# Output tail of the last token group: its four rows shared among VectorE, ScalarE and GpSimd, with one store per row

A Trainium2 kernel in raw Bass, reviewed for correctness before it was run.

## The reference

~~~python
import numpy as np
import jax
import jax.numpy as jnp
def _softmax(x, axis=-1):
    return jax.nn.softmax(x, axis=axis)
def _gelu(x):
    return jax.nn.gelu(x, approximate=True)
def _silu(x):
    return jax.nn.silu(x)
def _sigmoid(x):
    return jax.nn.sigmoid(x)
def _layernorm(x, axis=-1, eps=1e-05):
    m = jnp.mean(x, axis=axis, keepdims=True)
    v = jnp.var(x, axis=axis, keepdims=True)
    return (x - m) / jnp.sqrt(v + eps)
def _scatter_add(tgt, idx, src, axis=0):
    return tgt.at[idx].add(src)
def _segment_sum(src, seg, n):
    return jax.ops.segment_sum(src, seg, n)
kernel_name = 'mk_adaln_ffn_d1_seqx_r8_eb8bde'
def setup_inputs(seed: int=0):
    np.random.seed(seed)
    _w = jnp.asarray
    def _rec_inputs():
        import jax
        import jax.numpy as jnp
        _rk = jax.random.key(seed)
        x = -1.394e-06 + 0.9999 * jax.random.normal(jax.random.fold_in(_rk, 1), (128, 32, 256), jnp.float32)
        _lenS = 32 - jax.random.randint(jax.random.fold_in(_rk, 7), (128,), 0, max(1, 32 // 4) + 1, jnp.int32)
        _lenS2 = 32 - jax.random.randint(jax.random.fold_in(_rk, 8), (128,), 0, max(1, 32 // 4) + 1, jnp.int32)
        cond_2048 = -0.00499425 + 1.0058 * jax.random.normal(jax.random.fold_in(_rk, 11), (128, 256), jnp.float32)
        return (x, cond_2048)
    x, cond_2048 = _rec_inputs()
    def _L0_cond_setup():
        import jax, jax.numpy as jnp
        import numpy as np
        B, T, D = (16, 128, 256)
        key = jax.random.key(seed)
        k0, k1, k2, k3 = jax.random.split(key, 4)
        scale = 1.0 / np.sqrt(D)
        return {'initial_state': jax.random.normal(k0, (B, D), jnp.float32), 'inputs': jax.random.normal(k1, (B, T, D), jnp.float32), 'W_ih': jax.random.normal(k2, (D, 3 * D), jnp.float32) * scale, 'W_hh': jax.random.normal(k3, (D, 3 * D), jnp.float32) * scale, 'b_ih': jnp.zeros((3 * D,), jnp.float32), 'b_hh': jnp.zeros((3 * D,), jnp.float32)}
    _L0_cond_all = _L0_cond_setup()
    _L0_cond_in = {k: v for k, v in _L0_cond_all.items() if k in ('W_ih', 'W_hh', 'b_ih', 'b_hh')}
    del _L0_cond_all
    def _L0_ffn_setup():
        import jax, jax.numpy as jnp
        import numpy as np
        GROUP_SIZE = 64
        def ternary_quant(w_fp32, g=GROUP_SIZE):
            w = w_fp32.astype(jnp.bfloat16)
            w_g = w.reshape(-1, g)
            scale = jnp.clip(jnp.mean(jnp.abs(w_g), axis=-1, keepdims=True), 1e-08, None)
            q = jnp.clip(jnp.round(w_g / scale), -1, 1)
            w_hat = (q * scale).reshape(w.shape)
            return w + jax.lax.stop_gradient(w_hat - w)
        def rms_norm(x):
            eps = jnp.finfo(x.dtype).eps.astype(jnp.float32)
            xf = x.astype(jnp.float32)
            inv = jax.lax.rsqrt(jnp.mean(xf * xf, axis=-1, keepdims=True) + eps)
            return (xf * inv).astype(x.dtype)
        key = jax.random.key(seed)
        k1, k2, k3 = jax.random.split(key, 3)
        B, S, D = (2, 256, 256)
        H = 4 * D
        x = jax.random.normal(k1, (B, S, D), dtype=jnp.float32).astype(jnp.bfloat16)
        w_gate_up = jax.random.normal(k2, (2 * H, D), dtype=jnp.float32) * 0.02
        w_proj = jax.random.normal(k3, (D, H), dtype=jnp.float32) * 0.02
        return {'x': x, 'w_gate_up': w_gate_up, 'w_proj': w_proj}
    _L0_ffn_all = _L0_ffn_setup()
    _L0_ffn_in = {k: v for k, v in _L0_ffn_all.items() if k in ('w_gate_up', 'w_proj')}
    del _L0_ffn_all
    return {'x': x, 'cond_2048': cond_2048, 'L0_cond_W_ih': _L0_cond_in['W_ih'], 'L0_cond_W_hh': _L0_cond_in['W_hh'], 'L0_cond_b_ih': _L0_cond_in['b_ih'], 'L0_cond_b_hh': _L0_cond_in['b_hh'], 'L0_ffn_w_gate_up': _L0_ffn_in['w_gate_up'], 'L0_ffn_w_proj': _L0_ffn_in['w_proj']}
def reference(x, cond_2048, L0_cond_W_ih, L0_cond_W_hh, L0_cond_b_ih, L0_cond_b_hh, L0_ffn_w_gate_up, L0_ffn_w_proj):
    import jax
    import jax.numpy as jnp
    def _L0_cond_ref(initial_state, inputs, W_ih, W_hh, b_ih, b_hh):
        import jax, jax.numpy as jnp
        import numpy as np
        B, T, D = (16, 128, 256)
        def cell(h, x):
            gi = x @ W_ih + b_ih
            gh = h @ W_hh + b_hh
            i_r, i_z, i_n = jnp.split(gi, 3, axis=-1)
            h_r, h_z, h_n = jnp.split(gh, 3, axis=-1)
            r = jax.nn.sigmoid(i_r + h_r)
            z = jax.nn.sigmoid(i_z + h_z)
            n = jnp.tanh(i_n + r * h_n)
            h_new = (1.0 - z) * n + z * h
            return (h_new, h_new)
        xs = jnp.swapaxes(inputs, 0, 1)
        _, hs = jax.lax.scan(cell, initial_state, xs)
        return jnp.swapaxes(hs, 0, 1)
    def _L0_ffn_ref(x, w_gate_up, w_proj):
        import jax, jax.numpy as jnp
        import numpy as np
        GROUP_SIZE = 64
        def ternary_quant(w_fp32, g=GROUP_SIZE):
            w = w_fp32.astype(jnp.bfloat16)
            w_g = w.reshape(-1, g)
            scale = jnp.clip(jnp.mean(jnp.abs(w_g), axis=-1, keepdims=True), 1e-08, None)
            q = jnp.clip(jnp.round(w_g / scale), -1, 1)
            w_hat = (q * scale).reshape(w.shape)
            return w + jax.lax.stop_gradient(w_hat - w)
        def rms_norm(x):
            eps = jnp.finfo(x.dtype).eps.astype(jnp.float32)
            xf = x.astype(jnp.float32)
            inv = jax.lax.rsqrt(jnp.mean(xf * xf, axis=-1, keepdims=True) + eps)
            return (xf * inv).astype(x.dtype)
        wq_gu = ternary_quant(w_gate_up)
        gu = jnp.einsum('bsd,hd->bsh', x, wq_gu)
        gate, up = jnp.split(gu, 2, axis=-1)
        h = jax.nn.silu(gate) * up
        hn = rms_norm(h)
        wq_p = ternary_quant(w_proj)
        return jnp.einsum('bsh,dh->bsd', hn, wq_p)
    x = x + _L0_ffn_ref(_L0_cond_ref(cond_2048, x, L0_cond_W_ih, L0_cond_W_hh, L0_cond_b_ih, L0_cond_b_hh), L0_ffn_w_gate_up, L0_ffn_w_proj)
    return x
_drawn_inputs = setup_inputs
def setup_inputs(seed=0):
    import zlib
    import numpy as np
    out = dict(_drawn_inputs(seed))
    spreads = {'L0_cond_b_ih': (0.0, 0.1), 'L0_cond_b_hh': (0.0, 0.1)}
    factors = {}
    for name, (base, spread) in spreads.items():
        noise = np.random.default_rng([zlib.crc32(name.encode()), seed]).standard_normal(out[name].shape)
        drawn = base * np.exp(spread * noise) if base else spread * noise
        out[name] = jnp.asarray(drawn.astype(out[name].dtype))
    for name, factor in factors.items():
        out[name] = (out[name] * factor).astype(out[name].dtype)
    return out
~~~

## The kernel before

This version passed the check below.

Parts that the change does not touch are left out, as marked.

~~~python
from contextlib import ExitStack
import concourse.bass as bass
from concourse import mybir
ALU = mybir.AluOpType
ACT = mybir.ActivationFunctionType
F32 = mybir.dt.float32
F32R = mybir.dt.float32r
BF16 = mybir.dt.bfloat16
P = 128
KD = 2
GS = 4
QG = 64
EPS = 2.0 ** -23
RING = 4
LEAD = 8
SR = 12
XR = 24
PE_BEFORE = [["C6", "G0", "in", "C7", "U0", "G1", "S", "n"], ["G2", "U2", "in", "D0"],
             ["G4", "U4", "in", "D2"], ["G6", "U6", "in", "G7", "D4", "U7"]]
PE_AFTER = [["U1"], ["n", "G3", "U3", "D1"], ["n", "G5", "U5", "D3"], ["n", "D5"]]
PE_ONSET = [["G0", "in", "U0"], ["n", "G1", "U1"]]
PE_SECOND = [["G2", "U2", "in", "D0"], ["n", "G3", "D1", "U3"]]
PE_THIRD = [["G4", "U4", "in", "D2"], ["n", "G5", "D3", "U5"]]
PE_FIRST = [["G6", "U6", "in", "G7", "U7"], ["n", "D4", "D5"]]
PE_LAST = [["G6", "U6", "G7", "D4", "U7"], ["D5"]]
PE_ALONE = ["G0", "U0", "C6", "G1", "U1", "G2", "C7", "U2", "S", "G3", "U3", "G4", "D0", "D1", "U4", "D2", "G5",
            "U5", "D3", "G6", "U6", "D4", "G7", "U7", "D5"]
PE_END = ["G0", "C6", "U0", "G1", "U1", "C7", "G2", "U2", "S", "G3", "U3", "G4", "D0", "D1", "U4", "D2", "G5",
# ... lines 29 to 31 left out
def gru_ffn(nc, x, x_t, cond, cond_t, w_ih, w_hh, b_ih, b_hh, w_gate_up_t, w_proj_t, out):
    B, T, D = x.shape
    H = w_proj_t.shape[0]
    HT = H // P
    NG = T // GS
    G3 = 3 * D
    assert B == P and D == KD * P and HT == 8 and w_gate_up_t.shape[1] == 2 * H and GS == 4
    with ExitStack() as ctx:
        def sb(name, shape, dt=F32):
            return ctx.enter_context(nc.sbuf_tensor(name, shape, dt))
        def psum(name, shape):
            return ctx.enter_context(nc.psum_tensor(name, shape, F32))
        def sem(name):
            return ctx.enter_context(nc.semaphore(name))
        ps_rz = psum("ps_rz", [P, 512])
        ps_n = psum("ps_n", [P, 512])
        ps_ffn = psum("ps_ffn", [P, 3, 512])
        ps_out = psum("ps_out", [P, GS, D])
        ps_t = psum("ps_t", [P, 512])
        ps_hT = ps_t[:, 0:D].rearrange("p (k b) -> p k b", k=KD)
        ps_sq = ps_t[:, D:D + GS]
        x_ring = sb("x_ring", [P, XR, D])
        xT_all = sb("xT_all", [P, KD, T, P])
        cT = sb("cT", [P, KD, P])
# ... lines 56 to 67 left out
        table = sb("table", [P, 1])
        rz = sb("rz", [P, 2 * D])
        r_hn = sb("r_hn", [P, D])
        n_pre = sb("n_pre", [P, D])
# ... lines 72 to 89 left out
        ms = sb("ms", [P, GS])
        inv = sb("inv", [P, GS])
        minus_half = sb("minus_half", [P, GS])
        o_st = sb("o_st", [P, GS, D])
        wi, wh = (work[:, 4 * i:4 * i + 3, :].rearrange("p j c -> p (j c)")
                  .rearrange("p (k n) -> p k n", k=KD) for i in range(2))
        raw = x_ring[:].rearrange("p t d -> p (t d)")
        wgu = raw[:, 0:KD * 2 * H].rearrange("p (k n) -> p k n", k=KD)
        wpj = raw[:, KD * 2 * H:KD * 2 * H + HT * D].rearrange("p (j d) -> p j d", j=HT)
        q_diff, q_mag = (o_st[:, 2 * i:2 * i + 2, :].rearrange("p a c -> p (a c)").bitcast(BF16)
                         .rearrange("p (a c) -> p a c", a=2) for i in range(2))
        b_rows = xT_all[0:2, 0, LEAD:LEAD + 12, :].rearrange("p t b -> p (t b)")
        b_all = b_rows[:, 2 * D:6 * D]
        b_hi = hid_lo[0:2, 0:2, :].rearrange("p j c -> p (j c)")
        N_IN, RZ, N_HID = slice(0, D), slice(D, 3 * D), slice(3 * D, 4 * D)
        def both_n(rows):
            return rows.rearrange("p (g d) -> p g d", d=D)[:, 0:4:3, :]
        GATES = (slice(0, D), slice(2 * D, G3), slice(D, 2 * D))
        bias_part = work[:, 3, :]
        ld_x0, ld_x1, ld_x2, ld_x4, ld_xr, ld_x, ld_c, ld_cT, ld_b = (
            sem(n) for n in ("ld_x0", "ld_x1", "ld_x2", "ld_x4", "ld_xr", "ld_x", "ld_c", "ld_cT", "ld_b"))
        ld_wi, ld_wh = ([sem(f"{n}_{gate}") for gate in "rnz"] for n in ("ld_wi", "ld_wh"))
        ld_bias_n, ld_bias_rz = sem("ld_bias_n"), sem("ld_bias_rz")
        ld_w = [sem(f"ld_w{i}") for i in range(6)]
        zeroed, consts, warm_ok = sem("zeroed"), sem("consts"), sem("warm_ok")
        wi_hi_ok, wi_ok, wh_hi_ok, wh_ok = sem("wi_hi_ok"), sem("wi_ok"), sem("wh_hi_ok"), sem("wh_ok")
        b_zero_ok, b_sum_ok, b_hi_ok, b_split_ok = (sem(n) for n in ("b_zero_ok", "b_sum_ok", "b_hi_ok", "b_split_ok"))
        bias_ok = sem("bias_ok")
        q_sum = sem("q_sum")
        q_abs_ok, q_sign_ok, q_mean_ok = sem("q_abs_ok"), sem("q_sign_ok"), sem("q_mean_ok")
        q_scale_ok, q_diff_ok, q_keep_ok = sem("q_scale_ok"), sem("q_diff_ok"), sem("q_keep_ok")
        q_mag_ok, q_kept_ok, q_signed_ok, q_w_ok = (
            sem(n) for n in ("q_mag_ok", "q_kept_ok", "q_signed_ok", "q_w_ok"))
        r_sum, rz_sum, n_sum, hT = sem("r_sum"), sem("rz_sum"), sem("n_sum"), sem("hT")
        r_ok, rz_ok, n_ok, h_hi, x_hi = (sem(n) for n in ("r_ok", "rz_ok", "n_ok", "h_hi", "x_hi"))
        x_lo_early, c_lo = sem("x_lo_early"), sem("c_lo")
        rz_seed, n_seed = sem("rz_seed"), sem("n_seed")
        h_left, hT_left, h_hi_left, h_lo_left = (sem(n) for n in ("h_left", "hT_left", "h_hi_left", "h_lo_left"))
        wh_z_ok = sem("wh_z_ok")
        r_hn_ok, n_pre_ok, zh_ok, zm_n_ok, h_ok, h_lo, x_lo = (
            sem(n) for n in ("r_hn_ok", "n_pre_ok", "zh_ok", "zm_n_ok", "h_ok", "h_lo", "x_lo"))
        gate, up = sem("gate"), sem("up")
        sg_ok, hid_hi_ok, hid_sq_ok = sem("sg_ok"), sem("hid_hi_ok"), sem("hid_sq_ok")
        gsg_ok, hid_ok, hid_lo_ok = sem("gsg_ok"), sem("hid_ok"), sem("hid_lo_ok")
        sq_added, sq_last, lo_last = sem("sq_added"), sem("sq_last"), sem("lo_last")
        limb_1, limb_2, limb_3, rest_1 = (sem(n) for n in ("limb_1", "limb_2", "limb_3", "rest_1"))
        down, sq_tok, ms_ok, inv_ok, o_last, o_ok, stored = (
            sem(n) for n in ("down", "sq_tok", "ms_ok", "inv_ok", "o_last", "o_ok", "stored"))
        rows_read = sem("rows_read")
        def early(t):
            return t < LEAD
        def rz_bank(t):
            return ps_ffn[:, 2, :] if early(t) and t % 2 else ps_rz[:]
        def n_bank(t):
            return ps_ffn[:, 0, :] if early(t) and t % 2 else ps_n[:]
        z_early, zm_n_early = ps_ffn[:, 1, 0:D], ps_ffn[:, 1, D:2 * D]
        halves = (slice(0, P), slice(P, 2 * P))
        hT_early = (ps_t[:, 0:P], ps_ffn[:, 1, 0:P])
        def in_limbs(G):
            return G <= NG - 2
        limbs = [q[:, 0, :] for q in (q_mean, q_kept, q_scale)]
        def product(G, j, kind):
            return 2 * HT * G + 2 * j + ("gate", "up").index(kind)
        FIRST_ALONE = 2 * HT * (NG - 2)
        def product_bank(p):
            if p < FIRST_ALONE:
                return ps_ffn[:, p % 3, :]
            turn = (p - FIRST_ALONE) % 4
            return ps_rz[:] if turn == 0 else ps_ffn[:, (FIRST_ALONE + turn - 1) % 3, :]
        def gate_bank(G, j):
            return product_bank(product(G, j, "gate"))
        def up_bank(G, j):
            return product_bank(product(G, j, "up"))
        def last_tile(half):
            cols = slice(0, 2 * P) if half == "a" else slice(2 * P, 4 * P)
            banks = (gate_bank(NG - 1, HT - 1), up_bank(NG - 1, HT - 1)) if half == "a" else (ps_n[:], ps_rz[:])
            return cols, banks[0][:, cols], banks[1][:, cols], HT * NG + (half == "b")
        last_sq = (ps_sq[:, 0:2], up_bank(NG - 1, HT - 2)[:, 0:2])
        def state(parts, t):
            return parts[:, :, t % SR, :]
        def group_state(parts, G, k):
            first = GS * G % SR
            return parts[:, k, first:first + GS, :].rearrange("p s b -> p (s b)")
        units = [("gu", 0), ("gu", HT), ("pj", 0), ("gu", 4), ("gu", HT + 4), ("pj", 4)]
        NU = len(units)
        def unit_part(u, gate_up, proj):
            kind, r = units[u]
            if kind == "gu":
                return gate_up[:, :, r * P:(r + 4) * P]
            return proj[:, r:r + 4, :].rearrange("p j d -> p (j d)").rearrange("p (a c) -> p a c", a=2)
        q_sums = ps_out[:].rearrange("p s d -> p (s d)").rearrange("p (a c) -> p a c", a=2)
        block = ctx.enter_context(nc.Block())
        @block.sync
        def _(sp):
            gu = w_gate_up_t.rearrange("(k p) n -> p k n", p=P)
            pj = w_proj_t.rearrange("(j p) d -> p j d", p=P)
            xt = x_t.rearrange("(k p) t b -> p k t b", p=P)
            def load_unit(u):
                kind, r = units[u]
                cols = slice(r * P, (r + 4) * P)
                to, src = (wgu[:, :, cols], gu[:, :, cols]) if kind == "gu" else (wpj[:, r:r + 4], pj[:, r:r + 4])
                sp.dma_start(to, src).then_inc(ld_w[u], 16)
            def load_gate(i):
                for to, w, landed in ((wi, w_ih, ld_wi), (wh, w_hh, ld_wh)):
                    sp.dma_start(to[:, :, GATES[i]],
                                 w.rearrange("(k p) n -> p k n", p=P)[:, :, GATES[i]]).then_inc(landed[i], 16)
            def load_inputs(first, last, landed):
                sp.dma_start(xT_all[:, :, first:last, :], xt[:, :, first:last, :]).then_inc(landed, 16)
            for i, b in enumerate((b_ih, b_hh)):
                sp.dma_start(b_rows[:, i * G3:(i + 1) * G3], b.partition_broadcast(2)).then_inc(ld_b, 16)
            for i in range(3):
                load_gate(i)
            load_inputs(1, 2, ld_x1)
            sp.dma_start(h_nat[:, 1, :], cond).then_inc(ld_c, 16)
            load_inputs(2, 4, ld_x2)
            load_unit(0)
            load_unit(1)
            for i, b in enumerate((b_ih, b_hh)):
                sp.dma_start(bias[:, 1, i * D:(i + 1) * D], b[2 * D:G3].partition_broadcast(P)).then_inc(ld_bias_n, 16)
            load_inputs(4, LEAD, ld_x4)
            for u in range(2, NU):
                load_unit(u)
            sp.dma_start(bias[:, 0, :], b_ih[0:2 * D].partition_broadcast(P)).then_inc(ld_bias_rz, 16)
            sp.dma_start(bias_part, b_hh[0:2 * D].partition_broadcast(P)).then_inc(ld_bias_rz, 16)
            sp.wait_ge(b_split_ok, 2)
            sp.dma_start(xT_all[:, :, LEAD:T, :], xt[:, :, LEAD:T, :]).then_inc(ld_xr, 16)
            sp.wait_ge(q_sign_ok, NU)
            sp.dma_start(x_ring[:], x[:, 0:XR, :]).then_inc(ld_x, 16)
            for G in range(NG - 1):
                sp.wait_ge(o_ok, G + 1)
                sp.dma_start(out[:, bass.ts(G, GS), :], o_st[:]).then_inc(stored, 16)
                if G == (T - XR) // GS - 1:
                    sp.dma_start(x_ring[:, 0:T - XR, :], x[:, XR:T, :]).then_inc(ld_x, 16)
            for first, last in ((0, 2), (2, 3)):
                sp.wait_ge(o_last, last)
                sp.dma_start(out[:, T - GS + first:T - GS + last, :], o_st[:, first:last, :]).then_inc(stored, 16)
            sp.wait_ge(stored, 16 * (NG + 2))
        @block.gpsimd
        def _(pool):
            nc.gpsimd.memset(q_ones[:], 0.0).then_inc(zeroed, 1)
            nc.gpsimd.memset(ident[:], 0.0).then_inc(zeroed, 1)
            nc.gpsimd.memset(ones[:], 1.0).then_inc(consts, 1)
            nc.gpsimd.memset(minus_half[:], -0.5).then_inc(consts, 1)
            pool.wait_ge(zeroed, 2)
            nc.gpsimd.affine_select(out=ident[:], in_=ident[:], compare_op=ALU.not_equal, fill=1.0,
                                    base=0, pattern=[[-1, P]], channel_multiplier=1).then_inc(consts, 1)
            for h in range(P // QG):
                pool.wait_ge(consts, 3 + h)
                block_ones = q_ones[h * QG:(h + 1) * QG, h * QG:(h + 1) * QG]
                nc.gpsimd.memset(block_ones, 1.0).then_inc(consts, 1)
            pool.wait_ge(consts, 5)
            nc.gpsimd.memset(ones_b[:], 1.0).then_inc(consts, 1)
            def input_lo(t):
                pool.wait_ge(x_hi, t + 1)
                if t > 1:
                    pool.wait_ge(r_ok, min(t, LEAD))
                nc.gpsimd.tensor_tensor(xT_lo[:, t % 2], xT_all[:, :, t, :], f32(xT_hi[:, t % 2]),
                                        ALU.subtract).then_inc(x_lo_early, 1)
            input_lo(0)
            pool.wait_ge(wh_hi_ok, 3)
            nc.gpsimd.tensor_tensor(wh_lo[:, :, GATES[2]], wh[:, :, GATES[2]], f32(wh_hi[:, :, GATES[2]]),
                                    ALU.subtract).then_inc(wh_z_ok, 1)
            def quantised(u):
                pool.wait_ge(q_mag_ok, u + 1)
                pool.wait_ge(q_keep_ok, u + 1)
                pool.wait_ge(q_signed_ok, u)
                nc.gpsimd.tensor_tensor(q_kept[:], q_keep[:], q_mag, ALU.mult).then_inc(q_kept_ok, 1)
            def signed(u):
                pool.wait_ge(q_kept_ok, u + 1)
                pool.wait_ge(q_sign_ok, u + 1)
                if u:
                    pool.wait_ge(q_w_ok, u)
                nc.gpsimd.tensor_tensor(q_signed[:], q_kept[:], q_sign[:, u % 2], ALU.mult).then_inc(q_signed_ok, 1)
            for t in range(1, LEAD + 2):
                input_lo(t)
                if 4 <= t <= LEAD:
                    u, rest = divmod(t - 3, 2)
                    if rest:
                        signed(u)
                    else:
                        quantised(u)
                if LEAD - 3 < t < LEAD:
                    pool.wait_ge(ld_bias_rz, 32)
                    cols = slice(0, D) if t == LEAD - 2 else slice(D, 2 * D)
                    nc.gpsimd.tensor_tensor(bias[:, 0, cols], bias[:, 0, cols], bias_part[:, cols],
                                            ALU.add).then_inc(bias_ok, 1)
            def low_part(G, j):
                pool.wait_ge(hid_hi_ok, 8 * G + j + 1)
                nc.gpsimd.tensor_tensor(hid_lo[:, j % RING], hid[:, j % 2], f32(hid_hi[:, j % RING]),
                                        ALU.subtract).then_inc(hid_lo_ok, 1)
            def add_square(G, j):
                pool.wait_ge(hid_sq_ok, 8 * G + j + 1)
                if j > 1:
                    pool.wait_ge(sq_added, 7 * G + j - 1)
                nc.gpsimd.tensor_tensor(sq_sum[:], sq_sum[:], hid_sq[:, j % 2],
                                        ALU.add).then_inc(sq_added, 1)
            def tile(G, j):
                n = 8 * G + j
                if j == HT - 1 and in_limbs(G):
                    add_square(G, j)
                    low_part(G, j)
                    return
                if n == NG * HT - 3:
                    add_square(G, j)
                    return
                if n == NG * HT - 2:
                    add_square(G, j)
                    pool.wait_ge(hid_lo_ok, n)
                    low_part(G, j)
                    return
                low_part(G, j)
                if j:
                    add_square(G, j)
            def finish(G):
                pool.wait_ge(ms_ok, G + 1)
                nc.gpsimd.tensor_tensor(inv[:], ms[:], minus_half[:], ALU.pow).then_inc(inv_ok, 1)
            for G in range(NG):
                alone = G >= NG - 2
                if G:
                    tile(G - 1, 7)
                    if not alone:
                        finish(G - 1)
                for j in range(HT - 1):
                    if alone and j == 0:
                        pool.wait_ge(limb_3, G)
                    tile(G, j)
                    if alone and j == 0:
                        finish(G - 1)
            for half in range(2):
                pool.wait_ge(ms_ok, NG + half)
                cols = slice(2 * half, 2 * half + 2)
                nc.gpsimd.tensor_tensor(inv[:, cols], ms[:, cols], minus_half[:, cols], ALU.pow).then_inc(inv_ok, 1)
        @block.scalar
        def _(act):
            def r_gate(t):
                act.wait_ge(r_sum, t + 1)
                nc.scalar.activation(rz[:, 0:D], rz_bank(t)[:, 0:D], ACT.Sigmoid).then_inc(r_ok, 1)
            def z_gate(t):
                act.wait_ge(rz_sum, t + 1)
                nc.scalar.activation(z_early, rz_bank(t)[:, D:2 * D], ACT.Sigmoid).then_inc(rz_ok, 1)
            def rz_gates(t):
                act.wait_ge(rz_sum, t + 1)
                nc.scalar.activation(rz[:], ps_rz[:], ACT.Sigmoid).then_inc(rz_ok, 1)
            def seed_rz(t):
                act.wait_ge(rz_ok, t)
                if t == LEAD + 1:
                    act.wait_ge(bias_ok, 2)
                nc.scalar.copy(ps_rz[:], bias[:, 0, :]).then_inc(rz_seed, 1)
            def seed_n(t):
                act.wait_ge(n_pre_ok, t - 1 if t <= LEAD else t)
                nc.scalar.copy(n_bank(t), bias[:, 1, :]).then_inc(n_seed, 1)
            def n_gate(t):
                act.wait_ge(n_pre_ok, t + 1)
                nc.scalar.activation(n_act[:], n_pre[:], ACT.Tanh).then_inc(n_ok, 1)
            def state_hi(t):
                act.wait_ge(hT, t + 1)
                nc.scalar.copy(state(st_hi, t), ps_hT).then_inc(h_hi, 1)
            def state_hi_early(t):
                for k, (read, done) in enumerate(((hT_left, h_hi_left), (hT, h_hi))):
                    act.wait_ge(read, t + 1)
                    nc.scalar.copy(state(st_hi, t)[:, k], hT_early[k]).then_inc(done, 1)
            def input_hi(t):
                nc.scalar.copy(xT_hi[:, t % 2], xT_all[:, :, t, :]).then_inc(x_hi, 1)
            def silu_part(G, j):
                act.wait_ge(gate, 8 * G + j + 1)
                nc.scalar.activation(sg[:, j % 2], gate_bank(G, j), ACT.Sigmoid).then_inc(sg_ok, 1)
            def hidden_hi(G, j):
                act.wait_ge(hid_ok, 8 * G + j + 1)
                nc.scalar.copy(hid_hi[:, j % RING], hid[:, j % 2]).then_inc(hid_hi_ok, 1)
            def hidden_square(G, j):
                if j == 0:
                    if G >= NG - 2:
                        act.wait_ge(limb_3, G)
                    elif G:
                        act.wait_ge(sq_tok, G)
# ... lines 365 to 486 left out
            for t in range(LEAD, T):
                g, s = divmod(t, GS)
                G = g - LEAD // GS
# ... lines 490 to 518 left out
                    second_limb(G - 1)
                    hidden_hi(G, 0)
                    silu_part(G, 1)
                state_hi(t)
                if t == LEAD:
                    q_abs_of(5)
                if squares:
                    hidden_square(G, 0)
                else:
                    hidden_parts(G, 2 * s)
                if s < 3 and not squares:
                    silu_part(G, 2 * s + 1)
                if t == LEAD:
                    q_signs(4)
                if t == LEAD + 1:
                    q_weights(4)
                    q_signs(5)
            for G in (NG - 2, NG - 1):
                hidden_parts(G - 1, 7)
                silu_part(G, 0)
                first_limb(G - 1)
                silu_part(G, 1)
                hidden_hi(G, 0)
                second_limb(G - 1)
                silu_part(G, 2)
                hidden_square(G, 0)
                hidden_parts(G, 1)
                for j in range(3, HT if G < NG - 1 else HT - 2):
                    silu_part(G, j)
                    hidden_parts(G, j - 1)
            G = NG - 1
            hidden_hi(G, 5)
            silu_part(G, 6)
            hidden_square(G, 5)
            hidden_hi(G, 6)
            last_silu("a")
            hidden_square(G, 6)
            last_silu("b")
            last_hi("a")
            last_square("a")
            last_square("b")
            last_hi("b")
            act.wait_ge(o_last, GS)
            act.dma_start(out[:, T - 1, :], o_st[:, GS - 1, :]).then_inc(stored, 16)
        @block.vector
        def _(dve):
            def reset(t):
                dve.wait_ge(r_ok if early(t) else rz_ok, t + 1)
                dve.wait_ge(n_sum, t + 1)
                nc.vector.tensor_tensor(r_hn[:], rz[:, 0:D], n_bank(t)[:, D:2 * D], ALU.mult).then_inc(r_hn_ok, 1)
            def candidate(t):
                dve.wait_ge(r_hn_ok, t + 1)
                nc.vector.tensor_tensor(n_pre[:], r_hn[:], n_bank(t)[:, 0:D], ALU.add).then_inc(n_pre_ok, 1)
            def kept_state(t):
                if early(t):
                    dve.wait_ge(rz_ok, t + 1)
                nc.vector.tensor_tensor(zh[:], z_early if early(t) else rz[:, D:2 * D], h_nat[:, (t + 1) % 2, :],
                                        ALU.mult).then_inc(zh_ok, 1)
            def new_state(t):
                dve.wait_ge(n_ok, t + 1)
                dve.wait_ge(zh_ok, t + 1)
                nc.vector.scalar_tensor_tensor(out=zm_n[:], in0=rz[:, D:2 * D], scalar=1.0, in1=n_act[:],
                                               op0=ALU.subtract, op1=ALU.mult).then_inc(zm_n_ok, 1)
                dve.wait_ge(zm_n_ok, t + 1)
                nc.vector.tensor_tensor(h_nat[:, t % 2, :], zh[:], zm_n[:], ALU.subtract).then_inc(h_ok, 1)
            def new_state_early(t):
                dve.wait_ge(n_ok, t + 1)
                dve.wait_ge(zh_ok, t + 1)
                nc.vector.scalar_tensor_tensor(out=zm_n_early, in0=z_early, scalar=1.0, in1=n_act[:],
                                               op0=ALU.subtract, op1=ALU.mult).then_inc(zm_n_ok, 1)
                dve.wait_ge(zm_n_ok, t + 1)
                for c, done in zip(halves, (h_left, h_ok)):
                    nc.vector.tensor_tensor(h_nat[:, t % 2, c], zh[:, c], zm_n_early[:, c],
                                            ALU.subtract).then_inc(done, 1)
            def first_new_state():
                dve.wait_ge(n_ok, 1)
                dve.wait_ge(ld_c, 16)
                nc.vector.tensor_tensor(zh[:], h_nat[:, 1, :], n_act[:], ALU.subtract).then_inc(zh_ok, 1)
                dve.wait_ge(rz_ok, 1)
                dve.wait_ge(zh_ok, 1)
                nc.vector.tensor_tensor(zm_n_early, z_early, zh[:], ALU.mult).then_inc(zm_n_ok, 1)
                dve.wait_ge(zm_n_ok, 1)
                for c, done in zip(halves, (h_left, h_ok)):
                    nc.vector.tensor_tensor(h_nat[:, 0, c], zm_n_early[:, c], n_act[:, c], ALU.add).then_inc(done, 1)
            def state_lo_early(t):
                for k, (read, done) in enumerate(((h_hi_left, h_lo_left), (h_hi, h_lo))):
                    dve.wait_ge(read, t + 1 + k)
                    nc.vector.tensor_tensor(state(st_lo, t)[:, k], hT_early[k], f32(state(st_hi, t)[:, k]),
                                            ALU.subtract).then_inc(done, 1)
            def state_lo(t):
                dve.wait_ge(h_hi, t + 2)
                nc.vector.tensor_tensor(state(st_lo, t), ps_hT, f32(state(st_hi, t)),
                                        ALU.subtract).then_inc(h_lo, 1)
            def input_lo(t):
                dve.wait_ge(x_hi, t + 1)
                nc.vector.tensor_tensor(xT_lo[:, t % 2], xT_all[:, :, t, :], f32(xT_hi[:, t % 2]),
                                        ALU.subtract).then_inc(x_lo, 1)
            def gated(G, j):
                dve.wait_ge(sg_ok, 8 * G + j + 1)
                nc.vector.tensor_tensor(gsg[:, j % 2], sg[:, j % 2], gate_bank(G, j),
                                        ALU.mult).then_inc(gsg_ok, 1)
            def hidden(G, j):
                n = 8 * G + j
                dve.wait_ge(gsg_ok, n + 1)
                dve.wait_ge(up, n + 1)
                if n >= 2:
                    dve.wait_ge(hid_sq_ok, n - 1)
                    dve.wait_ge(hid_lo_ok, n - 1)
                nc.vector.tensor_tensor(hid[:, j % 2], gsg[:, j % 2], up_bank(G, j),
                                        ALU.mult).then_inc(hid_ok, 1)
            def mean_square(G):
                dve.wait_ge(sq_tok, G + 1)
                nc.vector.tensor_scalar(ms[:], ps_sq, 1.0 / H, EPS, ALU.mult,
                                        ALU.add).then_inc(ms_ok, 1)
            def last_mean(half):
                dve.wait_ge(sq_tok, NG + half)
                nc.vector.tensor_scalar(ms[:, 2 * half:2 * half + 2], last_sq[half], 1.0 / H, EPS, ALU.mult,
                                        ALU.add).then_inc(ms_ok, 1)
            def rows_out(G):
                dve.wait_ge(down, G + 1)
                dve.wait_ge(inv_ok, G + 1)
                dve.wait_ge(ld_x, 16 if GS * G < XR else 32)
                if G:
                    dve.wait_ge(stored, 16 * G)
                for s in range(GS):
                    if G == NG - 1 and s == 2:
                        dve.wait_ge(down, NG + 1)
                        dve.wait_ge(inv_ok, NG + 1)
                    last = nc.vector.scalar_tensor_tensor(
                        out=o_st[:, s, :], in0=ps_out[:, s, :], scalar=inv[:, s:s + 1],
                        in1=x_ring[:, (GS * G + s) % XR, :], op0=ALU.mult, op1=ALU.add)
                    if G == NG - 1:
                        last.then_inc(o_last, 1)
                    elif G >= NG - 3 and s == 1:
                        last.then_inc(rows_read, 1)
                if G < NG - 1:
                    last.then_inc(o_ok, 1)
            def last_gated(half):
                cols, gate_from, _, n = last_tile(half)
                dve.wait_ge(sg_ok, n)
                nc.vector.tensor_tensor(gsg[:, 1, cols], sg[:, 1, cols], gate_from, ALU.mult).then_inc(gsg_ok, 1)
            def last_hidden(half):
                cols, _, up_from, n = last_tile(half)
                dve.wait_ge(gsg_ok, n)
                dve.wait_ge(up, n)
                dve.wait_ge(hid_sq_ok, HT * NG - 2)
                dve.wait_ge(hid_lo_ok, HT * NG - 2)
                nc.vector.tensor_tensor(hid[:, 1, cols], gsg[:, 1, cols], up_from, ALU.mult).then_inc(hid_ok, 1)
            def last_lo(half):
                cols, _, _, n = last_tile(half)
                dve.wait_ge(hid_hi_ok, n)
                nc.vector.tensor_tensor(hid_lo[:, RING - 1, cols], hid[:, 1, cols], f32(hid_hi[:, RING - 1, cols]),
                                        ALU.subtract).then_inc(lo_last, 1)
            def first_rest(G):
                dve.wait_ge(limb_1, G + 1)
                nc.vector.tensor_tensor(sq_sum[:], sq_sum[:], limbs[0], ALU.subtract).then_inc(rest_1, 1)
            def third_limb(G):
                dve.wait_ge(limb_2, G + 1)
                dve.wait_ge(rest_1, G + 1)
                nc.vector.tensor_tensor(limbs[2], sq_sum[:], limbs[1], ALU.subtract).then_inc(limb_3, 1)
            def scales(u):
                dve.wait_ge(q_mean_ok, u + 1)
                nc.vector.tensor_scalar(q_scale[:], q_mean[:], 1e-8, None, ALU.max).then_inc(q_scale_ok, 1)
            def difference(u):
                dve.wait_ge(q_scale_ok, u + 1)
                nc.vector.tensor_tensor(q_diff, q_scale[:], q_abs[:, u % 2], ALU.subtract).then_inc(q_diff_ok, 1)
            def kept(u, halves=(0, 1)):
# ... lines 686 to 692 left out
            def magnitude(u):
                dve.wait_ge(q_diff_ok, u + 1)
                if u:
                    dve.wait_ge(q_kept_ok, u)
                nc.vector.tensor_tensor(q_mag, q_abs[:, u % 2], q_diff, ALU.add).then_inc(q_mag_ok, 1)
            def quantised(u):
                dve.wait_ge(q_mag_ok, u + 1)
# ... lines 700 to 711 left out
            dve.wait_ge(consts, 3)
            nc.vector.tensor_scalar(neg_ones[:], ident[:], 0.0, -1.0, ALU.mult, ALU.add)
            dve.wait_ge(ld_b, 32)
            nc.vector.tensor_tensor(b_all[:, RZ], b_all[:, RZ], b_rows[:, 0:2 * D], ALU.add).then_inc(b_sum_ok, 1)
            dve.wait_ge(b_zero_ok, 1)
            dve.wait_ge(b_hi_ok, 1)
# ... lines 718 to 779 left out
            for t in range(LEAD, T):
                g, s = divmod(t, GS)
                G = g - LEAD // GS
                last = g == NG - 1
                squares = G and s == 0
                if s and not (G and s == 1):
# ... lines 786 to 809 left out
                if s:
                    hidden(G, 2 * s)
                if s == 3 and not last:
                    gated(G, 7)
                    hidden(G, 7)
# ... lines 815 to 818 left out
                state_lo(t)
                if last and s == 3:
                    gated(G, 7)
                    hidden(G, 7)
# ... lines 823 to 868 left out
        def _(pe):
# ... lines 870 to 973 left out
            def down_product(G, j):
# ... lines 975 to 982 left out
                for part, ok in ((hid_hi, hid_hi_ok), (hid_lo, hid_lo_ok)):
                    pe.wait_ge(ok, 8 * G + j + 1)
                    for s in range(GS):
                        mm = pe.matmul(ps_out[:, s, :], part[:, j % RING, s * P:(s + 1) * P], wpT[:, j, :],
                                       start=(j == 0 and s % 2 == 0 and part is hid_hi),
                                       stop=(j == HT - 1 and part is hid_lo), skip_group_check=True)
                if j == HT - 1:
                    mm.then_inc(down, 1)
            def first_down(G):
                pe.wait_ge(hid_hi_ok, 8 * G + 1)
                pe.wait_ge(hid_lo_ok, 8 * G + 1)
                for steps in ((0, 1), (2, 3)):
# ... lines 995 to 998 left out
                    for part in (hid_hi, hid_lo):
                        for s in steps:
                            pe.matmul(ps_out[:, s, :], part[:, 0, s * P:(s + 1) * P], wpT[:, 0, :],
                                      start=s % 2 == 0 and part is hid_hi, stop=False, skip_group_check=True)
            def token_squares(G):
# ... lines 1004 to 1033 left out
            def down_part(part, ok, j, steps):
# ... lines 1035 to 1038 left out
                for s in steps:
                    mm = pe.matmul(ps_out[:, s, :], part[:, j % RING, s * P:(s + 1) * P], wpT[:, j, :],
                                   start=False, stop=part is hid_lo and j == HT - 1, skip_group_check=True)
                return mm
            def last_high():
                for first in (0, 2):
                    down_part(hid_hi, hid_hi_ok, HT - 2, (first, first + 1))
            def last_rows(s):
                steps = (s, s + 1)
                down_part(hid_hi, hid_hi_ok, HT - 1, steps)
                down_part(hid_lo, hid_lo_ok, HT - 2, steps)
                down_part(hid_lo, hid_lo_ok, HT - 1, steps).then_inc(down, 1)
            def last_squares(part):
                steps = (0, 1) if part in ("0", "a") else (2, 3)
                first = part in ("0", "2")
                if part == "0":
                    pe.wait_ge(ms_ok, NG - 1)
# ... lines 1056 to 1058 left out
                else:
                    pe.wait_ge(sq_last, 1 if part == "a" else 2)
                squares = sq_sum[:] if first else hid_sq[:, 1]
                for s in steps:
                    mm = pe.matmul(last_sq[s // 2][:, s % 2:s % 2 + 1], squares[:, s * P:(s + 1) * P], ones[:],
                                   start=first and s % 2 == 0, stop=not first, skip_group_check=True)
                if not first:
                    mm.then_inc(sq_tok, 1)
            def q_group_sums(u, halves=(0, 1)):
# ... lines 1068 to 1167 left out
            for t in range(LEAD, T):
                g, s = divmod(t, GS)
                G = g - LEAD // GS
# ... lines 1171 to 1205 left out
_INS = [('x', (0, 1, 2)), ('x', (2, 1, 0)), ('cond_2048', (0, 1)), ('cond_2048', (1, 0)),
        ('L0_cond_W_ih', (0, 1)), ('L0_cond_W_hh', (0, 1)), ('L0_cond_b_ih', (0,)), ('L0_cond_b_hh', (0,)),
        ('L0_ffn_w_gate_up', (1, 0)), ('L0_ffn_w_proj', (1, 0))]
_OUTS = [((128, 32, 256), 'float32')]
def kernel(**inputs):
# ... lines 1211 to 1216 left out
    for i, (name, axes) in enumerate(_INS):
        a = _np.ascontiguousarray(_np.transpose(inputs[name], axes))
        arrays[f"in_{i}_{name}_dram"] = a
        args.append(nc.dram_tensor(f"in_{i}_{name}_dram", a.shape, _mybir.dt.from_np(a.dtype), kind="ExternalInput").ap())
    for i, (shape, dtype) in enumerate(_OUTS):
        dt = _mybir.dt.from_np(_np.dtype(dtype))
        args.append(nc.dram_tensor(f"out_{i}_dram", shape, dt, kind="ExternalOutput").ap())
# ... lines 1224 to 1228 left out
~~~

## The change

The last group's four output rows were all scaled and added to the residual on VectorE, one after another, at the very end of the kernel. This version moves row 1 off that engine: ScalarE multiplies `ps_out[:, 1, :]` by its per-token `inv` into the idle `rz` buffer, and GpSimd adds the residual from `x_ring` and writes `o_st[:, 1, :]`. VectorE does rows 0, 2 and 3. Each row is stored as soon as it is ready, three from the sync queue and the last from ScalarE's queue, so the tail should be shorter.

~~~diff
--- before.py
+++ after.py
@@ -135,8 +135,9 @@
         limb_1, limb_2, limb_3, rest_1 = (sem(n) for n in ("limb_1", "limb_2", "limb_3", "rest_1"))
         down, sq_tok, ms_ok, inv_ok, o_last, o_ok, stored = (
             sem(n) for n in ("down", "sq_tok", "ms_ok", "inv_ok", "o_last", "o_ok", "stored"))
         rows_read = sem("rows_read")
+        row_scaled, row_1 = sem("row_scaled"), sem("row_1")
         def early(t):
             return t < LEAD
         def rz_bank(t):
             return ps_ffn[:, 2, :] if early(t) and t % 2 else ps_rz[:]
@@ -219,12 +220,17 @@
                 sp.wait_ge(o_ok, G + 1)
                 sp.dma_start(out[:, bass.ts(G, GS), :], o_st[:]).then_inc(stored, 16)
                 if G == (T - XR) // GS - 1:
                     sp.dma_start(x_ring[:, 0:T - XR, :], x[:, XR:T, :]).then_inc(ld_x, 16)
-            for first, last in ((0, 2), (2, 3)):
-                sp.wait_ge(o_last, last)
-                sp.dma_start(out[:, T - GS + first:T - GS + last, :], o_st[:, first:last, :]).then_inc(stored, 16)
-            sp.wait_ge(stored, 16 * (NG + 2))
+            def store_row(s):
+                sp.dma_start(out[:, T - GS + s, :], o_st[:, s, :]).then_inc(stored, 16)
+            sp.wait_ge(o_last, 1)
+            store_row(0)
+            sp.wait_ge(o_last, 2)
+            store_row(2)
+            sp.wait_ge(row_1, 1)
+            store_row(1)
+            sp.wait_ge(stored, 16 * (NG + 3))
         @block.gpsimd
         def _(pool):
             nc.gpsimd.memset(q_ones[:], 0.0).then_inc(zeroed, 1)
             nc.gpsimd.memset(ident[:], 0.0).then_inc(zeroed, 1)
@@ -318,8 +324,12 @@
             for half in range(2):
                 pool.wait_ge(ms_ok, NG + half)
                 cols = slice(2 * half, 2 * half + 2)
                 nc.gpsimd.tensor_tensor(inv[:, cols], ms[:, cols], minus_half[:, cols], ALU.pow).then_inc(inv_ok, 1)
+            pool.wait_ge(ld_x, 32)
+            pool.wait_ge(stored, 16 * (NG - 1))
+            pool.wait_ge(row_scaled, 1)
+            nc.gpsimd.tensor_tensor(o_st[:, 1, :], rz[:, 0:D], x_ring[:, (T - GS + 1) % XR, :], ALU.add).then_inc(row_1, 1)
         @block.scalar
         def _(act):
             def r_gate(t):
                 act.wait_ge(r_sum, t + 1)
@@ -557,9 +567,12 @@
             last_hi("a")
             last_square("a")
             last_square("b")
             last_hi("b")
-            act.wait_ge(o_last, GS)
+            act.wait_ge(down, NG)
+            act.wait_ge(inv_ok, NG)
+            nc.scalar.mul(rz[:, 0:D], ps_out[:, 1, :], inv[:, 1:2]).then_inc(row_scaled, 1)
+            act.wait_ge(o_last, GS - 1)
             act.dma_start(out[:, T - 1, :], o_st[:, GS - 1, :]).then_inc(stored, 16)
         @block.vector
         def _(dve):
             def reset(t):
@@ -639,9 +652,9 @@
                 dve.wait_ge(inv_ok, G + 1)
                 dve.wait_ge(ld_x, 16 if GS * G < XR else 32)
                 if G:
                     dve.wait_ge(stored, 16 * G)
-                for s in range(GS):
+                for s in range(GS) if G < NG - 1 else (0, 2, 3):
                     if G == NG - 1 and s == 2:
                         dve.wait_ge(down, NG + 1)
                         dve.wait_ge(inv_ok, NG + 1)
                     last = nc.vector.scalar_tensor_tensor(
~~~

## The check

The check is the build for the chip, then a run in the instruction-level simulator with its race detector on. The run must end, and the outputs must be finite and agree with the reference within bounds. The ways it can end:

A. it passes
B. a data race: two accesses to the same memory (SBUF, PSUM or DRAM) that nothing orders, a PSUM bank conflict among them
C. a semaphore race: a wait that different increments can meet, or an increment or clear that is not ordered with a wait and can change what the wait sees
D. deadlock or hang: instructions wait on each other for ever, whether the build finds the cycle, the simulator stops, or the run times out
E. NaN or inf turns up in an output or on the way
F. wrong values: finite, but they differ from the reference by more than the check allows
G. a read of memory that was never written or still holds another tile's data, or an access out of bounds
H. the build refuses the kernel: no space, an operand or instruction that the hardware rules do not allow, or a check of the builder such as low-precision accumulation
I. the chip stops the program with an error

## The review, before the run

With T = 32, GS = 4 and XR = 24, NG is 8 and the last group is G = 7.

**Semaphore counts.**
- `o_last`: the loop `(0, 2, 3)` gives three increments, after rows 0, 2 and 3. SP waits for 1 and 2, and ACT waits for `GS - 1` = 3 before storing row 3. These match.
- `stored`: seven group stores plus four row stores make 11, and the final wait is `16 * (NG + 3)` = 176. This matches.
- Pool's `stored >= 112` can only be met by the seven group stores. Row 0's store follows a VectorE row that itself waited for 112.
- `row_scaled` and `row_1` have one increment and one wait each.
- `rows_read` is raised only for G = 5 and 6, which still run `range(GS)`.
- The `s == 2` branch still fires, so rows 2 and 3 keep their waits on `down` and `inv_ok` for NG + 1.

**SBUF.**
- `rz[:, 0:D]` was last read by VectorE's `reset(T-1)`. The chain `r_hn_ok`, `candidate`, `n_pre_ok`, `n_gate` on ACT orders that read before the new write. Pool reads it after `row_scaled`.
- `inv[:, 1:2]` is written by the first half's `pow`, and ACT waits `inv_ok >= NG`. The second half writes columns 2:4 only.
- `x_ring` row is 29 % 24 = 5. It comes from the second load, covered by `ld_x >= 32`.
- `o_st[:, 1, :]`: the previous store has landed (112). VectorE no longer writes row 1 in this group, and SP stores it after `row_1`.

**Deadlock.** ACT's new waits come after `last_hi("b")`, its last contribution to the down products and squares. Pool's new waits come after its last `pow`. No cycle appears.

**Rules and numerics.** GpSimd touches only SBUF. ScalarE may read PSUM, and a [P, 1] scale is an ordinary ACTIVATE operand. The arithmetic is still an fp32 multiply, then an fp32 add.

**PSUM, the place that deserves the least trust.** `ps_out` is `[P, GS, D]` in fp32. A row is 256 × 4 = 1 KiB, so rows 0 and 1 share one 2 KiB bank and rows 2 and 3 share the next.

PE is safe. `down >= NG` means rows 0 and 1 are complete, and PE then writes only the other bank.

The two readers are not ordered against each other. VectorE reads `ps_out[:, 0, :]` after `down >= NG`, `inv_ok >= NG`, `ld_x` and `stored`. ACT reads `ps_out[:, 1, :]` after `act.wait_ge(down, NG)` and `act.wait_ge(inv_ok, NG)`. Neither waits for the other: ACT's `o_last` wait comes after its multiply, and VectorE never waits for `row_scaled`.

Both can be released by the same `inv_ok` or `down` increment. By the Trainium skill's VectorE cycle table, VectorE needs about (120 + 256) / 0.96 ≈ 390 ns and ScalarE about (172 + 256) / 1.2 ≈ 360 ns. They would probably overlap almost wholly, on all four quadrants.

The Trainium skill's PSUM page says two engines on one bank and quadrant at once collide, reads against reads and disjoint columns included, and that the readers mostly get wrong data. The bytes do not overlap, so a byte-only race test would miss this; a bank-level test would report it.

Elsewhere in the visible code, ACT and VectorE reads of one bank are chained: `gated` waits for `sg_ok`, and `state_lo` for `h_hi`. `last_tile` puts its two halves in different banks. This read pair has no such chain.

An `act.wait_ge(o_last, 1)` before the multiply would order the pair, since VectorE's later rows lie in the other bank. The remaining doubt is whether the detector counts two reads.

Chances: A 34%, B 57%, C 2%, D 1%, E 1%, F 1%, G 1%, H 2%, I 1%.

Forecast: B

## The result

The version failed with a data race.

~~~text
PsumBankConflict: PSUM bank conflict (core 0): DVE READ(ps_out) and the earlier Activation READ(ps_out) both use PSUM bank 5, partitions 0-31, and nothing orders them: the earlier instruction is Activation instruction #444 and engine DVE is only synchronized with Activation instructions through #443. Two engines may not access one 2048-byte PSUM bank within the same 32-partition quadrant at the same time, reads included and whether or not their bytes overlap (here partitions 0-127 on Activation and 0-127 on DVE): the bank is one single-ported RAM per partition and the hardware does not arbitrate. On trn2 the NEFF runs to completion and NRT reports TRAINIUM_NC_ERROR_TYPE_PSUM_COLLISION (NRT_EXEC_COMPLETED_WITH_ERR, code 1004), a colliding read can return corrupted data and a colliding Activation or DVE write is mostly dropped; measured for every pairing of a PE write, an Activation read or write and a DVE read or write in one block, clean across quadrants and across banks. Order the two with a semaphore wait, or put them on different banks. (neuron-cc's scheduler fences such pairs, in a pass concourse does not run; Tile serializes the accesses to each PSUM bank.)
Prior Instruction I-1351 : ACT Activation wait:S[inv_ok]>=8 out=[dt.float32@rz_set:[[512, 128], [1, 256]]] in=[dt.float32@ps_out_set+256:[[1024, 128], [1, 256]], 0, dt.float32@inv_set+1:[[4, 128], [1, 1]], 0] func=ActivationFunctionType.Identity  update:S[row_scaled]++1
Current Instruction I-2533 : DVE TensorScalarPtr wait:S[stored]>=112 out=[dt.float32@o_st_set:[[1024, 128], [1, 256]]] in=[dt.float32@ps_out_set:[[1024, 128], [1, 256]], dt.float32@inv_set:[[4, 128], [1, 1]], dt.float32@x_ring_set+1024:[[6144, 128], [1, 256]]] op0=AluOpType.mult reverse0=False op1=AluOpType.add reverse1=False apply_transpose=False is_tensor_scalar_addr=False is_scalar_tensor_tensor=True is_tensor_tensor_scan=False negate_second_output=False  update:S[o_last]++1
~~~

## The repair

A later version passed the same check. Against the failing version:

~~~diff
--- before.py
+++ after.py
@@ -130,19 +130,19 @@
             sem(n) for n in ("r_hn_ok", "n_pre_ok", "zh_ok", "zm_n_ok", "h_ok", "h_lo", "x_lo"))
         gate, up = sem("gate"), sem("up")
         sg_ok, hid_hi_ok, hid_sq_ok = sem("sg_ok"), sem("hid_hi_ok"), sem("hid_sq_ok")
         gsg_ok, hid_ok, hid_lo_ok = sem("gsg_ok"), sem("hid_ok"), sem("hid_lo_ok")
         sq_added, sq_last, lo_last = sem("sq_added"), sem("sq_last"), sem("lo_last")
         limb_1, limb_2, limb_3, rest_1 = (sem(n) for n in ("limb_1", "limb_2", "limb_3", "rest_1"))
         down, sq_tok, ms_ok, inv_ok, o_last, o_ok, stored = (
             sem(n) for n in ("down", "sq_tok", "ms_ok", "inv_ok", "o_last", "o_ok", "stored"))
         rows_read = sem("rows_read")
-        row_scaled, row_1 = sem("row_scaled"), sem("row_1")
+        row_scaled, row_0 = sem("row_scaled"), sem("row_0")
         def early(t):
             return t < LEAD
         def rz_bank(t):
             return ps_ffn[:, 2, :] if early(t) and t % 2 else ps_rz[:]
         def n_bank(t):
             return ps_ffn[:, 0, :] if early(t) and t % 2 else ps_n[:]
         z_early, zm_n_early = ps_ffn[:, 1, 0:D], ps_ffn[:, 1, D:2 * D]
         halves = (slice(0, P), slice(P, 2 * P))
         hT_early = (ps_t[:, 0:P], ps_ffn[:, 1, 0:P])
@@ -218,23 +218,23 @@
             sp.dma_start(x_ring[:], x[:, 0:XR, :]).then_inc(ld_x, 16)
             for G in range(NG - 1):
                 sp.wait_ge(o_ok, G + 1)
                 sp.dma_start(out[:, bass.ts(G, GS), :], o_st[:]).then_inc(stored, 16)
                 if G == (T - XR) // GS - 1:
                     sp.dma_start(x_ring[:, 0:T - XR, :], x[:, XR:T, :]).then_inc(ld_x, 16)
             def store_row(s):
                 sp.dma_start(out[:, T - GS + s, :], o_st[:, s, :]).then_inc(stored, 16)
             sp.wait_ge(o_last, 1)
-            store_row(0)
+            store_row(1)
             sp.wait_ge(o_last, 2)
             store_row(2)
-            sp.wait_ge(row_1, 1)
-            store_row(1)
+            sp.wait_ge(row_0, 1)
+            store_row(0)
             sp.wait_ge(stored, 16 * (NG + 3))
         @block.gpsimd
         def _(pool):
             nc.gpsimd.memset(q_ones[:], 0.0).then_inc(zeroed, 1)
             nc.gpsimd.memset(ident[:], 0.0).then_inc(zeroed, 1)
             nc.gpsimd.memset(ones[:], 1.0).then_inc(consts, 1)
             nc.gpsimd.memset(minus_half[:], -0.5).then_inc(consts, 1)
             pool.wait_ge(zeroed, 2)
             nc.gpsimd.affine_select(out=ident[:], in_=ident[:], compare_op=ALU.not_equal, fill=1.0,
@@ -322,19 +322,19 @@
                     if alone and j == 0:
                         finish(G - 1)
             for half in range(2):
                 pool.wait_ge(ms_ok, NG + half)
                 cols = slice(2 * half, 2 * half + 2)
                 nc.gpsimd.tensor_tensor(inv[:, cols], ms[:, cols], minus_half[:, cols], ALU.pow).then_inc(inv_ok, 1)
             pool.wait_ge(ld_x, 32)
             pool.wait_ge(stored, 16 * (NG - 1))
             pool.wait_ge(row_scaled, 1)
-            nc.gpsimd.tensor_tensor(o_st[:, 1, :], rz[:, 0:D], x_ring[:, (T - GS + 1) % XR, :], ALU.add).then_inc(row_1, 1)
+            nc.gpsimd.tensor_tensor(o_st[:, 0, :], rz[:, 0:D], x_ring[:, (T - GS) % XR, :], ALU.add).then_inc(row_0, 1)
         @block.scalar
         def _(act):
             def r_gate(t):
                 act.wait_ge(r_sum, t + 1)
                 nc.scalar.activation(rz[:, 0:D], rz_bank(t)[:, 0:D], ACT.Sigmoid).then_inc(r_ok, 1)
             def z_gate(t):
                 act.wait_ge(rz_sum, t + 1)
                 nc.scalar.activation(z_early, rz_bank(t)[:, D:2 * D], ACT.Sigmoid).then_inc(rz_ok, 1)
             def rz_gates(t):
@@ -564,19 +564,19 @@
             last_silu("a")
             hidden_square(G, 6)
             last_silu("b")
             last_hi("a")
             last_square("a")
             last_square("b")
             last_hi("b")
             act.wait_ge(down, NG)
             act.wait_ge(inv_ok, NG)
-            nc.scalar.mul(rz[:, 0:D], ps_out[:, 1, :], inv[:, 1:2]).then_inc(row_scaled, 1)
+            nc.scalar.mul(rz[:, 0:D], ps_out[:, 0, :], inv[:, 0:1]).then_inc(row_scaled, 1)
             act.wait_ge(o_last, GS - 1)
             act.dma_start(out[:, T - 1, :], o_st[:, GS - 1, :]).then_inc(stored, 16)
         @block.vector
         def _(dve):
             def reset(t):
                 dve.wait_ge(r_ok if early(t) else rz_ok, t + 1)
                 dve.wait_ge(n_sum, t + 1)
                 nc.vector.tensor_tensor(r_hn[:], rz[:, 0:D], n_bank(t)[:, D:2 * D], ALU.mult).then_inc(r_hn_ok, 1)
             def candidate(t):
@@ -647,19 +647,21 @@
                 dve.wait_ge(sq_tok, NG + half)
                 nc.vector.tensor_scalar(ms[:, 2 * half:2 * half + 2], last_sq[half], 1.0 / H, EPS, ALU.mult,
                                         ALU.add).then_inc(ms_ok, 1)
             def rows_out(G):
                 dve.wait_ge(down, G + 1)
                 dve.wait_ge(inv_ok, G + 1)
                 dve.wait_ge(ld_x, 16 if GS * G < XR else 32)
                 if G:
                     dve.wait_ge(stored, 16 * G)
-                for s in range(GS) if G < NG - 1 else (0, 2, 3):
+                for s in range(GS) if G < NG - 1 else (1, 2, 3):
+                    if G == NG - 1 and s == 1:
+                        dve.wait_ge(row_scaled, 1)
                     if G == NG - 1 and s == 2:
                         dve.wait_ge(down, NG + 1)
                         dve.wait_ge(inv_ok, NG + 1)
                     last = nc.vector.scalar_tensor_tensor(
                         out=o_st[:, s, :], in0=ps_out[:, s, :], scalar=inv[:, s:s + 1],
                         in1=x_ring[:, (GS * G + s) % XR, :], op0=ALU.mult, op1=ALU.add)
                     if G == NG - 1:
                         last.then_inc(o_last, 1)
                     elif G >= NG - 3 and s == 1:
~~~

## Which parts matter

Each of these was run through the same check:

- only the part of the repair at lines 573 to 573 (from `nc.scalar.mul(rz[:, 0:D], ps_out[:, 1, :], inv[:, 1:2]).then_inc(row_s`) of the failing version: failed with a data race, as before
- only the part of the repair at lines 656 to 656 (from `for s in range(GS) if G < NG - 1 else (0, 2, 3):`) of the failing version: failed with a data race ("RaceCondition: Single-core race (core 0) / WRITE(o_st) without proper synchronization with prior op WRITE(o_st) which is DVE instruction #459, but this WRITE is only synchronized with DVE instructions through #458. / Prior Instruction I-2534 : DVE TensorScalarPtr wait:S[row_scaled]>=1 out=[dt.float32@o_st_set+256:[[1024, 128], [1, 256]]] in=[dt.float32@ps_out_set+256:[[1024, 128], [1, 256]], dt.float32@inv_set+1:[[4, 128], [1, 1]], dt.float32@x_ring_set+1280:[[6144, 128], [1, 256]]] op0=AluOpType.mult reverse0=False op1=AluOpType.add reverse1=False apply")
- the repair without its part at lines 573 to 573 (from `nc.scalar.mul(rz[:, 0:D], ps_out[:, 1, :], inv[:, 1:2]).then_inc(row_s`) of the failing version: gave wrong values ("output 0 (128, 32, 256): relative error 8.261e-02 (under 2e-2 is asked for); farthest at (86, 28, 21): -0.26301059126853943 for 1.8427932262420654")
- the repair without its part at lines 656 to 656 (from `for s in range(GS) if G < NG - 1 else (0, 2, 3):`) of the failing version: failed with a data race, as before

## Why

**The fault.** `ps_out` is `[P, GS, D]` in fp32. One row is 256 × 4 = 1024 bytes, so rows 0 and 1 fill one 2048-byte bank and rows 2 and 3 the next. Counting one bank each for `ps_rz` and `ps_n` and three for `ps_ffn`, rows 0 and 1 lie in bank 5, the bank in the message.

Before the change VectorE read all four rows, one after another. The change gives row 1 to ScalarE:

`nc.scalar.mul(rz[:, 0:D], ps_out[:, 1, :], inv[:, 1:2]).then_inc(row_scaled, 1)`

VectorE keeps row 0, through `for s in range(GS) if G < NG - 1 else (0, 2, 3):`. Two engines now read halves of one bank over all 128 partitions.

ScalarE is released by `act.wait_ge(down, NG)` and `act.wait_ge(inv_ok, NG)`. VectorE is released by `down`, `inv_ok`, `ld_x` and `stored`. The printed instructions show the last of these on each side, `inv_ok` >= 8 and `stored` >= 112. None of these semaphores is raised by the other engine's read.

In the other direction, `act.wait_ge(o_last, GS - 1)` stands after the multiply, so it orders only the store. `row_scaled` is awaited by GpSimd alone. So VectorE is synchronised with ScalarE only through #443, while the multiply is #444.

**What the repair does.** Three things change together:
- ScalarE and GpSimd take row 0.
- VectorE takes rows 1, 2 and 3.
- VectorE executes `dve.wait_ge(row_scaled, 1)` before its first row.

The wait is the cure. `row_scaled` is raised by the ScalarE instruction itself, so its read of bank 5 is over before VectorE touches the bank. ScalarE reads no PSUM afterwards. This is a real ordering and does not merely silence the check.

The runs of parts agree:
- Line 573 alone moves ScalarE to row 0 and adds no order. It fails as before, because both engines then read row 0 in the same bank.
- The repair without the part at line 656 also fails as before. The swapped rows and renamed semaphore do not help.
- The part at line 656 alone no longer gives the bank conflict. VectorE now writes `o_st[:, 1, :]` (offset 256 in the message) while GpSimd still writes the same row, and the run stops on that write pair. The second writer is cut off in the message; that it is GpSimd's add follows from the code.
- The repair without line 573 reports no race. ScalarE scales row 1, but GpSimd adds the row 0 residual and writes `o_st[:, 0, :]`. The farthest error, at token 28 = `T - GS`, is that row. The bank order therefore holds even with ScalarE on row 1.

The swap of rows is thus not what removes the conflict. The edits at line 573, in GpSimd's add and in SP's stores, and the rename to `row_0`, only keep rows and buffers consistent once VectorE takes row 1.

**What is not settled.** A smaller repair would keep row 1 on ScalarE and make VectorE wait for `row_scaled` before row 0 of the last group: not run. The opposite order, `act.wait_ge(o_last, 1)` before the multiply, is also not run. Nothing shown says which order gives the shorter tail.

## On a chip

Yes, it can do harm if the two reads overlap in time: the Trainium skill's PSUM page reports ScalarE-read against VectorE-read on one bank and quadrant raising the collision error on every execute measured, disjoint columns included, with colliding readers mostly getting wrong data. In that case the run would be expected to end with status 1004, and rows 0 and 1 of the last group could be corrupted; the page also reports wrong data without the error near the edge of the overlap. No chip run of this kernel is shown, so whether the two reads would overlap there is not settled.

## The review in hindsight

The review forecast B and named this pair. The deciding step was to turn the shape into banks, "A row is 256 × 4 = 1 KiB, so rows 0 and 1 share one 2 KiB bank", and then list each engine's waits and find that "Neither waits for the other: ACT's `o_last` wait comes after its multiply, and VectorE never waits for `row_scaled`."

Both facts are confirmed by the tool: bank 5 on both sides, and VectorE synchronised with ScalarE only through the instruction before the multiply.

The remaining 34% on A rested on whether the detector counts two reads. It does: the message says "reads included and whether or not their bytes overlap". The estimate of 390 ns and 360 ns was not needed, since the report rests on missing order rather than on measured overlap.

The order it proposed, `act.wait_ge(o_last, 1)`, is not the one the repair took and remains not run.

## What to carry to other kernels

When work on one PSUM tensor is split between VectorE and ScalarE, compute which 2 KiB bank each slice falls in, and treat two slices of one bank that share a 32-partition quadrant as a conflict even if both engines only read and the bytes are disjoint. For each such pair, find a wait on one engine, placed before its access, that shows the other's access complete, directly or through a chain of waits on other engines; sharing a producer's semaphore orders neither against the other. When rows then move between engines, move the scale, the residual, the output slice and the store together: the partial repairs here gave a write race on `o_st` and a wrong row 28.
